# A change to a kernel

A Trainium2 kernel in raw Bass. Each change is traced through the code before it is run; then its result is given, and at the end why.

## The inputs

From the reference program:

~~~python
kernel_name = 'mk_gnn_resnorm_d1_gnn_r64_0eac73'
_drawn_inputs = setup_inputs
def setup_inputs(seed: int=0):
    np.random.seed(seed)
    _w = jnp.asarray
    def _rec_inputs():
        import jax
        import jax.numpy as jnp
        _gk = jax.random.key(seed)
        x = -0.000202 + 1 * jax.random.normal(jax.random.fold_in(_gk, 1), (100000, 128), jnp.float32)
        src = jax.random.randint(jax.random.fold_in(_gk, 2), (50000,), 0, 100000, jnp.int32)
        dst = jnp.minimum((100000 * jax.random.uniform(jax.random.fold_in(_gk, 3), (50000,)) ** 2.0).astype(jnp.int32), 99999)
        _o = jnp.argsort(dst, stable=True)
        src = src[_o]
        dst = dst[_o]
        return (x, src, dst)
    x, src, dst = _rec_inputs()
    def _L0_gnn_setup():
        import jax, jax.numpy as jnp
        import numpy as np
        N_NODES = 50000
        N_EDGES = 12500
        IN_CH = 128
        OUT_CH = 128
        key = jax.random.key(seed)
        k1, k2, k3, k4 = jax.random.split(key, 4)
        x = jax.random.normal(k1, (N_NODES, IN_CH), dtype=jnp.float32)
        edge_index = jax.random.randint(k2, (2, N_EDGES), 0, N_NODES, dtype=jnp.int64)
        W = jax.random.normal(k3, (OUT_CH, IN_CH), dtype=jnp.float32) / np.sqrt(IN_CH)
        b = jax.random.normal(k4, (OUT_CH,), dtype=jnp.float32) * 0.01
        agg_weight = jnp.ones((1,), dtype=jnp.float32)
        return {'x': x, 'edge_index': edge_index, 'W': W, 'b': b, 'agg_weight': agg_weight}
    _L0_gnn_all = _L0_gnn_setup()
    _L0_gnn_in = {k: v for k, v in _L0_gnn_all.items() if k in ('W', 'b', 'agg_weight')}
    del _L0_gnn_all
    return {'x': x, 'src': src, 'dst': dst, 'L0_gnn_W': _L0_gnn_in['W'], 'L0_gnn_b': _L0_gnn_in['b'], 'L0_gnn_agg_weight': _L0_gnn_in['agg_weight']}
def setup_inputs(seed=0):
    import zlib
    import numpy as np
    out = dict(_drawn_inputs(seed))
    spreads = {}
    factors = {'L0_gnn_b': 8.0}
    for name, (base, spread) in spreads.items():
        noise = np.random.default_rng([zlib.crc32(name.encode()), seed]).standard_normal(out[name].shape)
        drawn = base * np.exp(spread * noise) if base else spread * noise
        out[name] = jnp.asarray(drawn.astype(out[name].dtype))
    for name, factor in factors.items():
        out[name] = (out[name] * factor).astype(out[name].dtype)
    return out
~~~

## The kernel

This version passes the check below. Parts that the changes do not touch are left out, as marked.

~~~python
import concourse.bass as bass
from concourse import mybir
from contextlib import ExitStack
def gnn_resnorm_kernel(nc, x, src, dst, W, b, agg_weight, hi_scratch, place_scratch, out, most=128):
    f32, i32 = mybir.dt.float32, mybir.dt.int32
    bf16, f16, f32r = mybir.dt.bfloat16, mybir.dt.float16, mybir.dt.float32r
    ALU, ACT, AX = mybir.AluOpType, mybir.ActivationFunctionType, mybir.AxisListType.X
    P = 128
    N, D = x.shape
    E = src.shape[0]
    GN = 4 * P
    G = N // GN
    PL = (N - G * GN) // 4
    GA = G + 1
    SPAN_BITS, LISTS, TAIL = 14, 67, 152
# ... lines 16 to 20 left out
    NB = len(FIRST)
# ... lines 22 to 38 left out
    def homes(places):
        home, freed, holds, at = [], [], [-1] * places, 0
        for mine in CLASS:
            if at + len(mine) > places:
                at = 0
# ... lines 44 to 49 left out
    LO = 16
    LO_BITS = 4
    HI = -(-(NB + 1) // 8)
    NS = HI * LO // 2
    C = -(-E // P)
    BC = 16
    HC = BC // 2
    B = -(-C // BC)
    CA = B * BC
    KB = 4
    BY_PE = [11] * (B - 2) + [14, C - (B - 1) * BC]
    SCATTERS = C - sum(BY_PE)
    PAD = 1 << 17
    FULL = 1 << 30
    RING = 8
    HOTS = 3
    SHARP = float(1 << 17)
    R = 8
    RO = 4
# ... lines 69 to 77 left out
    EPS = 1e-5
    XG_HOME, XG_FREED = homes(XG)
    XS_HOME, XS_FREED = homes(XS)
    assert HI < 64 and HC == 8 and NS > NB and (GA * GN - 1) * LISTS < 1 << 24 and 1 << LO_BITS == LO and CA <= KB * P and GN == 512 and NB <= 512 and N <= 1 << 17
    ctx = ExitStack()
    with ctx:
        def sb(name, shape, dt=f32):
            return ctx.enter_context(nc.sbuf_tensor(name, shape, dt))
        def sem(name):
            return ctx.enter_context(nc.semaphore(name))
# ... lines 88 to 90 left out
        ones = sb("ones", [P, P])
        ident = sb("ident", [P, P])
        earlier = sb("earlier", [P, P])
        ident_bf = sb("ident_bf", [P, P], bf16)
        ages = sb("ages", [P, 8, P], bf16)
# ... lines 96 to 101 stand in the diff
        part = sb("part", [P, 1])
        part_half = sb("part_half", [P, 1])
        upper_half = sb("upper_half", [P, 1])
        ones_deg = sb("ones_deg", [P, 32], bf16)
        eps = sb("eps", [P, 1])
# ... lines 107 to 111 left out
        b_res = sb("b_res", [P, D])
        b_parts = sb("b_parts", [P, 3, D], bf16)
        b_acc = sb("b_acc", [P, D])
        b_row = sb("b_row", [P, 3])
        b3 = sb("b3", [P, D], bf16)
        xt = sb("xt", [P, R, 4, D])
        src_rows, dst_rows, e0, e1, e2, pos, chunk, bucket = (xt[:, u].bitcast(i32) for u in range(R))
# ... lines 119 to 125 stand in the diff
        word_col = sb("word_col", [P, KB * P, 2])
        w1_col, w2_col = word_col[:, :, 0], word_col[:, :, 1]
        ratio_col = sb("ratio_col", [P, KB * P])
        src_col = sb("src_col", [P, KB * P])
        dst_col = sb("dst_col", [P, KB * P])
        src_idx = sb("src_idx", [P, KB * P], i32)
        dst_idx = sb("dst_idx", [P, KB * P], i32)
        counts = sb("counts", [HI, LO])
        guard = sb("guard", [HI, LO])
        excess = sb("excess", [HI, LO // 2])
        excess_row = sb("excess_row", [1, NS])
        spill_row = sb("spill_row", [1, NS + 1])
        zero_row = sb("zero_row", [1, NS])
        spilled = sb("spilled", [HI, LO // 2])
        head_end = sb("head_end", [HI, LO // 2])
        origin = sb("origin", [P, LO], bf16)
        most_hi = sb("most_hi", [HI, 1])
        most_all = sb("most_all", [P, 1])
        over = sb("over", [P, 1], i32)
        before_now = sb("before_now", [P, 2, 2, (HC + 1) * LO], bf16)
# ... lines 146 to 152 left out
        scattered = sb("scattered", [P, NB, 2])
        turned = turn[:].rearrange("p a k r -> p (a k r)")
# ... lines 155 to 160 left out
        with ExitStack() as sorting:
            def sort_sb(name, shape, dt):
                return sorting.enter_context(nc.sbuf_tensor(name, shape, dt))
# ... lines 164 to 199 left out
        bank = [ctx.enter_context(nc.psum_tensor(f"bank{i}", [P, 512], f32)) for i in range(8)]
        TABLES = bank[0:2]
        PREFIX = bank[2:4]
        SORT = bank[4:6]
        SAME = bank[6:8]
        AGG, OUT, DEG = bank[0:2], bank[2:4] + bank[6:8], bank[4:6]
# ... lines 206 to 211 stand in the diff
        s_w = sem("s_w")
        s_bp = sem("s_bp")
        s_rows = sem("s_rows")
        s_hi_rows = sem("s_hi_rows")
        s_cols = sem("s_cols")
        s_cvt = sem("s_cvt")
        s_hilo = sem("s_hilo")
# ... lines 219 to 226 left out
        s_zero = sem("s_zero")
# ... lines 228 to 245 left out
        s_blank = sem("s_blank")
# ... lines 247 to 256 left out
        s_sel = sem("s_sel")
# ... lines 258 to 266 left out
        s_stats = sem("s_stats")
        s_std = sem("s_std")
# ... lines 269 to 274 stand in the diff
        z_hg = sem("z_hg")
        z_pT = sem("z_pT")
# ... lines 277 to 313 left out
                        stage(g, g % R, g // R)
        assert SHARED == 3 and GA % 2 == 0 and STORE_LAG < R and R % 2 == 0 and AHEAD < LANDS and max(WIDTH) <= GN
# ... lines 316 to 328 stand in the diff
                             ).then_inc(landed, 16)
            sp.dma_start(w_sb[:], W).then_inc(s_w, 16)
            sp.dma_start(b_bc[:], b.rearrange("(o d) -> o d", o=1).broadcast_to([P, D])).then_inc(s_w, 16)
            sp.dma_start(aw[:], agg_weight.rearrange("(o d) -> o d", o=1).broadcast_to([P, 1])).then_inc(s_w, 16)
# ... lines 333 to 335 left out
            def load_rows(k):
                at_least(sp, s_hiT, k - 1)
                for half in range(2):
                    first = (2 * k + half) * (HC * P)
                    sp.dma_start(hi_row[half * 64:half * 64 + 64, k % 2], hi_scratch[first:first + HC * P].rearrange(
                        "(o n) -> o n", o=1).broadcast_to([64, HC * P])).then_inc(s_hrow[k % 2], 16)
            def load_ages(k):
                sp.wait_ge(s_hiT, k + 1)
                sp.dma_start(oh_hiT[HI:HI + 65:64, k % HOTS], ages[HI:HI + 65:64].rearrange("p c e -> p (c e)")
                             ).then_inc(s_ages[k % HOTS], 16)
            load_rows(0)
            load_rows(1)
            blank = place_scratch[0:P * NB].rearrange("(p t) w -> p (t w)", p=P)
            sp.wait_ge(s_blank, 1)
# ... lines 350 to 355 stand in the diff
                at_least(sp, s_h, g - R + 1)
                if g == G:
                    sp.dma_start(xt[0:PL, u], x[G * GN:N, :].rearrange("(p j) d -> p j d", j=4)).then_inc(s_x[u], 16)
# ... lines 359 to 368 stand in the diff
                load_ages(k)
                if X_FROM <= k < X_FROM + STORE_LAG:
                    load(k - X_FROM, k - X_FROM, 0)
            sp.wait_ge(s_scatter, 16 * SCATTERS)
            sp.dma_start(scattered[:].rearrange("p t w -> p (t w)"), blank).then_inc(s_scattered, 16)
            sp.wait_ge(s_over, 1)
            flag = sp.value_load(over[0:1, 0:1], min_val=0, max_val=1)
            with sp.If(flag):
# ... lines 377 to 380 left out
                def pass_group(g, rows, p):
                    sp.wait_ge(z_store, g * 16 + 16)
                    sp.dma_start(h[0:p, 0], rows).then_inc(z_h, 16)
                    sp.wait_ge(z_norm, g + 1)
                    sp.dma_start(rows, h[0:p, 0]).then_inc(z_store, 16)
                with sp.Fori(0, G) as g:
                    pass_group(g, out[bass.ds(g * GN, GN), :].rearrange("(p j) d -> p j d", j=4), P)
                pass_group(G, out[G * GN:N, :].rearrange("(p j) d -> p j d", j=4), PL)
                sp.wait_ge(z_store, G * 16 + 32)
            with sp.Else():
                sp.wait_ge(s_place, C - SCATTERS)
                def store(g, u, n):
# ... lines 393 to 395 left out
                    if g == G:
                        sp.dma_start(out[G * GN:N, :].rearrange("(p j) d -> p j d", j=4), y[0:PL, u]).then_inc(s_st[u], 16)
                    else:
                        sp.dma_start(out[bass.ds(g * GN, GN), :].rearrange("(p j) d -> p j d", j=4), y[:, u]
                                     ).then_inc(s_st[u], 16)
                rounds([(load, 0), (store, STORE_LAG)], STORE_LAG)
                for u in range(R):
# ... lines 403 to 438 stand in the diff
                pool.nop(nofuse=True)
                for i in range(BY_PE[k], BC):
# ... lines 441 to 443 left out
            pool.wait_ge(s_over, 1)
            flag = pool.value_load(over[0:1, 0:1], min_val=0, max_val=1)
# ... lines 446 to 451 stand in the diff
                pool.wait_ge(z_init, 4)
                with pool.Fori(0, C) as c:
# ... lines 454 to 468 left out
            with pool.Else():
# ... lines 470 to 472 left out
                for g in range(GA):
                    for k in CLASS[g]:
# ... lines 475 to 482 left out
                        nc.gpsimd.indirect_dma_start(
                            out=xg[:, XG_HOME[k]], out_offset=None, in_=x,
                            in_offset=bass.IndirectOffsetOnAxis(ap=table[:, k, 0:1], axis=0)
# ... lines 486 to 498 stand in the diff
            turn_rows(bank[2], turn[:, 2])
            for k in range(B):
                pe.wait_ge(s_ohk, k + 1)
                for i in range(BC):
                    last = nc.tensor.matmul(SORT[0][0:HI, 0:LO], hi_of(k, i), lo_of(k, i),
# ... lines 504 to 519 stand in the diff
                return PREFIX[k % 2][half * 64:half * 64 + HI, 0:(HC + 1) * LO]
            def prefix(k):
                at_least(pe, s_bnow, 2 * (k - 1))
                for i in range(HC):
                    left = HC - i
                    for half in range(2):
                        nc.tensor.matmul(counted(k, half)[:, (i + 1) * LO:].rearrange("h (c l) -> h c l", l=LO),
                                         hi_of(k, half * HC + i),
                                         lo_of(k, half * HC + i).unsqueeze(1).broadcast_to([P, left, LO]),
                                         start=(i == 0), stop=False, skip_group_check=True)
            def carry(k, half):
                if half:
                    pe.wait_ge(s_bnow, 2 * k + 1)
                    where, carried = ident_bf[:, 0:HI], before_now[:, k % 2, 0, HC * LO:]
                elif k:
                    pe.wait_ge(s_bnow, 2 * k)
                    where, carried = ident_bf[:, 64:64 + HI], before_now[:, 1 - k % 2, 1, HC * LO:]
                else:
                    pe.wait_ge(s_origin, 2)
                    where, carried = ident_bf[:, 0:HI], origin[:]
                nc.tensor.matmul(counted(k, half).rearrange("h (c l) -> h c l", l=LO), where,
                                 carried.unsqueeze(1).broadcast_to([P, HC + 1, LO]),
                                 start=False, stop=True, skip_group_check=True).then_inc(s_prefix, 1)
            tiles_of = lambda c: range(c % 2 * HC + c // 2 * 4, c % 2 * HC + c // 2 * 4 + 4)
            def same(k, c):
                for both in (c, c + 1):
                    at_least(pe, s_samec, k * 4 + (both - 1))
                for j in range(4):
                    for both in (c, c + 1):
                        one_hot = hot(k, tiles_of(both)[j])[both % 2 * 64:both % 2 * 64 + 64]
                        last = nc.tensor.matmul(SAME[both % 2][:, j * P:(j + 1) * P], one_hot, one_hot,
                                                start=True, stop=True, skip_group_check=True)
                        if j == 3:
                            last.then_inc(s_same, 1)
            def add(k, c):
                pe.wait_ge(s_samec, k * 4 + (c + 1))
                for j, i in enumerate(tiles_of(c)):
                    ranks = SORT[k % 2][:, i * LO:(i + 1) * LO]
                    nc.tensor.matmul(ranks, hot(k, i), before_now[:, k % 2, i // HC, i % HC * LO:(i % HC + 1) * LO],
                                     start=True, stop=False, skip_group_check=True)
# ... lines 560 to 568 stand in the diff
                lo, hi = part
                for i in range(lo, hi):
                    no = before_tile(k, i)
                    pe.wait_ge(s_oh, 2 * no + 2)
                    pe.wait_ge(s_oh2, no + 1)
                    for w, hot in ((0, oh_s1[:, no % RING]), (1, oh_s2[:, no % RING])):
# ... lines 575 to 581 stand in the diff
                if k:
                    place(k - 1, part_of(k, 0))
                carry(k, 1)
# ... lines 585 to 587 left out
                add(k, 0)
# ... lines 589 to 591 left out
                pe.wait_ge(s_bnow, 2 * k + 2)
                add(k, 1)
# ... lines 594 to 600 stand in the diff
            pe.wait_ge(s_samec, 4 * B)
            for _ in range(64):
                nc.tensor.matmul(SAME[0][:], ident_bf[:], ages[:, 0:4].rearrange("p c e -> p (c e)"),
                                 start=True, stop=True, skip_group_check=True)
            pe.wait_ge(s_over, 1)
# ... lines 606 to 611 stand in the diff
                    pe.wait_ge(z_xgT, 2 * c + 2)
                    nc.tensor.matmul(pR, ones[:], diag[:], start=True, stop=True)
# ... lines 614 to 617 left out
            with pe.Else():
                pe.wait_ge(s_decoded, 1)
                def lists_of(g):
                    return [(XG_HOME[k], XS_HOME[k], slice(lo, hi), slice(at, at + hi - lo)) for k, lo, hi, at in PARTS[g]]
                def aggregate(g, u, n):
# ... lines 623 to 627 left out
                    for i, (xg_at, at, cols, nodes) in enumerate(lists):
# ... lines 629 to 632 left out
                        last = nc.tensor.matmul(AGG[q][:, nodes], xl[:, at], sel[:, at, cols],
                                                start=False, stop=(i == len(lists) - 1), skip_group_check=True)
                    last.then_inc(s_sum, 1)
                    if q == 1:
                        at_least(pe, s_degc, g // 2 - 1)
                        even, odd = lists_of(g - 1), lists
                        for i in range(max(len(even), len(odd))):
                            for row, group in ((0, even), (32, odd)):
                                if i < len(group):
                                    xg_at, at, cols, nodes = group[i]
                                    last = nc.tensor.matmul(DEG[g // 2 % 2][row:row + 32, nodes], ones_deg[:], sel[:, at, cols],
                                                            start=(i == 0), stop=(i == len(group) - 1), skip_group_check=True)
                        last.then_inc(s_agg, 2)
                def project(g, u, n):
                    pe.wait_ge(s_aggc, g + 1)
                    nodes = [slice(j * P, (j + 1) * P) for j in range(4)]
                    if u % 2 == 0:
                        pe.wait_ge(s_degc, g // 2 + 1)
                        at_least(pe, s_h, g - 2)
                        for j in range(4):
                            for odd in range(2):
                                rows = slice(odd * 32, odd * 32 + 32)
                                nc.tensor.matmul(OUT[(u + odd) % RO][:, nodes[j]], deg[rows, g // 2 % 2, nodes[j]], b3[rows],
                                                 start=(j == 0), stop=False, skip_group_check=True)
                    for j in range(4):
                        last = nc.tensor.matmul(OUT[u % RO][:, nodes[j]], aggT[:, u % RO, nodes[j]], wT[:], start=False, stop=True,
                                                skip_group_check=True)
                    last.then_inc(s_out, 1)
                rounds([(aggregate, 0), (project, 2)])
        @block.vector
        def _(dve):
            step_no = [0]
            def after(ins):
                step_no[0] += 1
                ins.then_inc(s_bp, 1)
                dve.wait_ge(s_bp, step_no[0])
# ... lines 669 to 674 stand in the diff
            after(V.tensor_scalar(e2, src_rows, 2, P - 1, LSR, AND))
            after(V.tensor_tensor(pos, e0, e1, OR))
            after(V.tensor_tensor(pos, pos, e2, OR))
            after(V.tensor_scalar(bucket, pos, float(LISTS), None, ALU.mult))
            after(V.tensor_scalar(e0, bucket, SPAN_BITS + LO_BITS - 1, None, LSR))
            V.tensor_copy(turn[:, 1], e0).then_inc(s_rows, 1)
            V.tensor_scalar(e1, bucket, SPAN_N - 1, None, AND)
            after(V.tensor_scalar(e2, bucket, SPAN_BITS, LO // 2 - 1, LSR, AND))
            after(V.tensor_scalar(e1, e1, float(TAIL_FROM), None, ALU.is_ge))
            V.scalar_tensor_tensor(turn[:, 2], e2, 2.0, e1, ALU.mult, ALU.add).then_inc(s_rows, 1)
            V.tensor_copy(hi_rows[:], e0).then_inc(s_hi_rows, 1)
            dve.wait_ge(s_cols, 2)
            V.tensor_copy(hi_col[:], bank[1][:]).then_inc(s_hilo, 1)
# ... lines 688 to 694 stand in the diff
                    [P, BC // 2, width, 2])
                digits = lambda width: iota_hi[:, 0:width].unsqueeze(1).broadcast_to([P, BC // 2, width, 2])
                V.tensor_tensor(oh_lo[:, k], pairs(lo_col, LO), digits(LO), ALU.is_equal)
                V.tensor_tensor(oh_hi[:, k], pairs(hi_col, HI), digits(HI), ALU.is_equal).then_inc(s_ohk, 1)
            def hots(k):
                dve.wait_ge(s_hrow[k % 2], 32 * (k // 2) + 32)
# ... lines 701 to 735 stand in the diff
            origins = origin[0:HI].rearrange("h (c two) -> h c two", two=2)
            V.tensor_copy(origins[:, :, 0], spilled[:]).then_inc(s_origin, 1)
            V.tensor_tensor(origins[:, :, 1], spilled[:], heads, ALU.add).then_inc(s_origin, 1)
# ... lines 739 to 754 stand in the diff
            def rank(k, q, hots_some):
                if 1 <= k < B - 1:
                    hots(k + 1)
                hots_some(0, BY_PE[k - 1] if k else 0)
                if k == 1:
                    after(V.reciprocal(ratio_col[:, early:], w1_col[:, early:]))
                    V.tensor_tensor(ratio_col[:, early:], w2_col[:, early:], ratio_col[:, early:], ALU.mult
                                    ).then_inc(s_ratio, 1)
                dve.wait_ge(s_q, k + 1)
                V.tensor_tensor(own[:].rearrange("p (c two) l -> p c two l", two=2),
                                SORT[q][:, 0:BC * LO].rearrange("p (c two l) -> p c two l", two=2, l=LO),
                                oh_lo[:, k].rearrange("p c l two -> p c two l"), ALU.mult).then_inc(s_own, 1)
                dve.wait_ge(s_own, k + 1)
# ... lines 768 to 773 stand in the diff
                V.scalar_tensor_tensor(slot[:, q], place_at[:], float(2 * P - 1), beyond[:], ALU.min, ALU.subtract
                                       ).then_inc(s_slot, 1)
                if k == 0:
                    dve.wait_ge(s_mxT, 1)
                    after(V.tensor_reduce(most_all[:], SORT[1][:, 0:HI], AX, ALU.max))
                    V.tensor_scalar(over[:], most_all[:], float(most), None, ALU.is_gt).then_inc(s_over, 1)
                if k < B - 1:
                    dve.wait_ge(s_slot, 2 * k + 2)
                    V.scalar_tensor_tensor(place_row[:, k], slot[:, q], float(NB), t_now[:, q], ALU.mult, ALU.add
                                           ).then_inc(s_row, 1)
            def spread(k, q, lo, hi):
                dve.wait_ge(s_slot, 2 * k + 2)
                for i in range(lo, hi):
                    no = before_tile(k, i)
                    at_least(dve, s_place, no - RING + 1)
                    V.tensor_scalar(oh_s1[:, no % RING], iota_nb[:, 0:P], slot[:, q, i:i + 1],
                                    w1_col[:, k * BC + i:k * BC + i + 1], ALU.is_equal, ALU.mult).then_inc(s_oh, 1)
                    V.tensor_scalar(oh_t[:, no % RING], iota_nb[:], t_now[:, q, i:i + 1], None, ALU.is_equal).then_inc(s_oh, 1)
            lagging(rank, spread)
            dve.wait_ge(s_over, 1)
            flag = dve.value_load(over[0:1, 0:1], min_val=0, max_val=1)
            dve.wait_ge(s_place, C - SCATTERS)
            dve.wait_ge(s_scattered, 16)
            i1, i2 = tab1.bitcast(i32), tab2.bitcast(i32)
            other1, other2 = (scattered[:, :, w].bitcast(i32) for w in range(2))
            def decode_rows(c):
                V.tensor_tensor(i1[:, c], TABLES[0][:, c].bitcast(i32), other1[:, c], OR)
                after(V.tensor_tensor(i2[:, c], TABLES[1][:, c].bitcast(i32), other2[:, c], OR))
                V.tensor_scalar(emp[:, c], i1[:, c], FULL, FULL, XOR, AND)
                V.tensor_scalar(tabi[:, c], i1[:, c], 8191 << 16, 12, AND, LSR)
                after(V.tensor_scalar(low4[:, c], i2[:, c], 15 << 25, 25, AND, LSR))
                V.tensor_tensor(low4[:, c], low4[:, c], tabi[:, c], OR)
                after(V.tensor_scalar(tabq[:, c], emp[:, c], 30, None, LSR))
                return V.scalar_tensor_tensor(table[:, c, 0], tabq[:, c], part[:], low4[:, c], ALU.mult, ALU.add)
            def decode_nodes(c):
                V.tensor_scalar(emp[:, c], emp[:, c], 20, None, LSR)
                after(V.tensor_scalar(tabi[:, c], i2[:, c], (GN - 1) << 16, 16, AND, LSR))
                return V.tensor_tensor(table[:, c, 1], tabi[:, c], emp[:, c], OR)
# ... lines 812 to 815 left out
            with dve.If(flag):
                dve.wait_ge(z_init, 4)
                with dve.Fori(0, C) as c:
                    mine = src_col[:, bass.ds(c, 1)]
                    V.tensor_copy(now_dst[:], dst_idx[:, bass.ds(c, 1)]).then_inc(z_now, 1)
                    V.tensor_copy(now_src[:], src_idx[:, bass.ds(c, 1)]).then_inc(z_now, 1)
                    dve.wait_ge(z_pT, c + 1)
                    V.tensor_copy(xgT[:], pT).then_inc(z_xgT, 1)
                    V.tensor_scalar(diag[:], ident[:], mine, None, ALU.mult).then_inc(z_xgT, 1)
                    dve.wait_ge(z_msg_ps, c + 1)
                    V.tensor_tensor(msg[:], pM, baw[:], ALU.add).then_inc(z_msg, 1)
# ... lines 827 to 831 left out
                    V.tensor_scalar(skip[:], cnt[:], 1.0, float(1 << 20), ALU.min, ALU.mult).then_inc(z_cnt, 1)
                    dve.wait_ge(z_cnt, 3 * c + 2)
                    V.tensor_tensor(widx[:], skip[:], mine, ALU.add).then_inc(z_cnt, 1)
# ... lines 835 to 837 left out
                    V.tensor_tensor(msg[:], pC, hg[:], ALU.add).then_inc(z_hnew, 1)
                def layernorm(p, g):
                    dve.wait_ge(z_h, 16 * g + 16)
                    hh, qq = h[0:p, 0], xt[0:p, 0]
                    V.tensor_reduce(st[0:p, 0, :], hh, AX, ALU.add).then_inc(z_var, 1)
                    dve.wait_ge(z_var, 5 * g + 1)
                    V.tensor_scalar(st[0:p, 1, :], st[0:p, 0, :], 1.0 / D, None, ALU.mult).then_inc(z_var, 1)
# ... lines 845 to 848 left out
                    V.tensor_tensor(qq, hh, hh, ALU.mult).then_inc(z_sq, 1)
                    dve.wait_ge(z_sq, g + 1)
                    V.tensor_reduce(st[0:p, 2, :], qq, AX, ALU.add).then_inc(z_var, 1)
                    dve.wait_ge(z_var, 5 * g + 4)
                    V.tensor_scalar(st[0:p, 0, :], st[0:p, 2, :], 1.0 / D, EPS, ALU.mult, ALU.add).then_inc(z_var, 1)
# ... lines 854 to 863 left out
            with dve.Else():
                after(decode_nodes(others))
                def select(g, u, n):
                    mine = CLASS[g]
                    into = slice(XS_HOME[mine[0]], XS_HOME[mine[-1]] + 1)
                    rows = slice(XG_HOME[mine[0]], XG_HOME[mine[-1]] + 1)
                    at_least(dve, s_agg, (XS_FREED[g] + 1) // 2 * 2)
                    dve.wait_ge(s_land[g % LANDS], 16 * sum(len(CLASS[i]) for i in range(g % LANDS, g + 1, LANDS)))
                    V.tensor_tensor(rest[:, into], xg[:, rows], top[:, rows, :, 1], ALU.subtract).then_inc(s_upper, 1)
# ... lines 873 to 876 left out
                    V.tensor_tensor(xl[:, into], rest[:, into], middle[:, into, :, 1], ALU.subtract).then_inc(s_lower, 1)
                def add_x(g, u, n):
# ... lines 879 to 881 left out
                    V.tensor_tensor(h[:, u].rearrange("p j d -> p (j d)"), OUT[u % RO][:],
                                    xt[:, u].rearrange("p j d -> p (j d)"), ALU.add).then_inc(s_h, 1)
                def moments(g, u, n):
                    dve.wait_ge(s_h, g + 1)
                    for j in range(0, 4, 2):
                        V.bn_stats(stats[:, u, j:j + 2].rearrange("p two f -> p (two f)"),
                                   h[:, u, j:j + 2].rearrange("p two d -> p d two")).then_inc(s_stats, 1)
# ... lines 889 to 892 left out
                def recentre(g, u, n):
                    if u % 2:
                        dve.wait_ge(s_rstd, g // 2 * 2 + 1)
                        V.scalar_tensor_tensor(shift[:, u - 1:u + 1], stats[:, u - 1:u + 1, :, 1], -1.0, rstd[:, u - 1:u + 1],
                                               ALU.mult, ALU.mult).then_inc(s_rstd, 1)
# ... lines 898 to 904 left out
                def one(stage, g):
# ... lines 906 to 908 left out
                for g in range(lead(0)):
                    one(select, g)
                for g in range(GA + 1):
                    one(add_x, g)
                    for ahead in range(g + lead(g), g + 1 + lead(g + 1)):
                        one(select, ahead)
                    one(moments, g)
                    if g == GA - 1:
                        normalise_rest(g - 2)
                    one(invert, g - 1)
                    one(recentre, g - 1)
                for g in range(GA - 2, GA):
# ... lines 921 to 930 stand in the diff
                q, rows = k % 2, slice(half * 64, half * 64 + HI)
                act.wait_ge(s_prefix, 2 * k + half + 1)
                at_least(act, s_q, k - 1)
                nc.scalar.copy(before_now[rows, q, half], PREFIX[q][rows, 0:(HC + 1) * LO]).then_inc(s_bnow, 1)
            def same(k, c):
                act.wait_ge(s_same, k * 4 + (c + 1))
                nc.scalar.activation(same_hi[:, c].rearrange("p j e -> p (j e)"), SAME[c % 2][:], ACT.Sigmoid,
                                     bias=age_bar[:], scale=SHARP).then_inc(s_samec, 1)
            def second_word(k, part):
                lo, hi = part
# ... lines 941 to 945 left out
                    nc.scalar.activation(oh_s2[:, no % RING], oh_s1[:, no % RING], ACT.Copy, scale=ratio_col[:, k * BC + i:k * BC + i + 1]
                                         ).then_inc(s_oh2, 1)
# ... lines 948 to 958 stand in the diff
                same(k, 2)
                same(k, 3)
            second_word(B - 2, part_of(B - 1, 2))
            second_word(B - 1, (0, BY_PE[B - 1]))
# ... lines 963 to 968 stand in the diff
                with act.Fori(0, G) as g:
                    root(P, g)
                root(PL, G)
            with act.Else():
                def keep_sums(g, u, n):
                    act.wait_ge(s_sum, g + 1)
                    at_least(act, s_out, g - 3)
                    nc.scalar.copy(aggT[:, u % RO], AGG[u % 2][:]).then_inc(s_aggc, 1)
                    if u % 2:
                        act.wait_ge(s_agg, g + 1)
                        nc.scalar.copy(deg[0:64, g // 2 % 2], DEG[g // 2 % 2][0:64]).then_inc(s_degc, 1)
                def spread_of(g, u, n):
                    if u % 2:
                        act.wait_ge(s_stats, 2 * g + 2)
                        nc.scalar.activation(std[:, u - 1:u + 1], stats[:, u - 1:u + 1, :, 2], ACT.Sqrt, bias=eps[:],
# ... lines 984 to 1010 left out
~~~

## The check

Each version is built for the chip and then run in the instruction-level simulator with its race detector on. The run must end, and the outputs must be finite and agree with the reference within bounds. A version can fail by a data race, a semaphore race, a deadlock, NaN or inf, wrong values, a read of memory that it has not written, or a refusal by the build. The simulator fills memory that was never written with NaN and refuses most reads of bytes that still belong to an earlier tile. The race detector takes semaphore waits and drains, with what follows from them, as order. Queue order serves between TensorE's matmuls and transposes, except in the row-tile case below; on another engine it does not order a compute instruction's write after an earlier compute instruction's read, whatever the distance. It also counts as data races, when nothing orders them, two engines on one PSUM bank and 32-partition quadrant, reads included; two matmuls from different row tiles of one tiling mode into one bank and quadrant; and two Pool instructions in which different Q7 cores both read or both write the same 16 partitions, the cores being counted from each operand's start partition. A wait on an engine's compute instruction covers its earlier compute instructions. Most reads of SBUF or PSUM bytes last written under another tensor's name are refused, padding included.

## Change 1, to the kernel above

~~~diff
--- before.py
+++ after.py
@@ -96,6 +96,7 @@
         age_of = sb("age_of", [P, 1])
         age_square = sb("age_square", [P, 1])
         age_bar = sb("age_bar", [P, 1])
+        warm = sb("warm", [P, 1])
         iota_nb = sb("iota_nb", [P, NB], f16)
         iota_win = sb("iota_win", [P, 2 * GN], f16)
         iota_hi = sb("iota_hi", [P, HI, 2], bf16)
@@ -119,7 +120,7 @@
         word1 = sb("word1", [P, KB, P], i32)
         word2 = sb("word2", [P, KB, P], i32)
         hi_rows = sb("hi_rows", [P, KB, P], bf16)
-        turn = sb("turn", [P, 5, KB, P])
+        turn = sb("turn", [P, 6, KB, P])
         t_col = sb("t_col", [P, KB * P])
         hi_col = sb("hi_col", [P, KB * P], bf16)
         lo_col = sb("lo_col", [P, KB * P], bf16)
@@ -206,6 +207,8 @@
         pT, pM, pR, pC = (bank[i][:, 0:P] for i in range(4))
         s_fill = sem("s_fill")
         s_const = sem("s_const")
+        s_late = sem("s_late")
+        s_warm = sem("s_warm")
         s_made = sem("s_made")
         s_src = sem("s_src")
         s_dst = sem("s_dst")
@@ -269,6 +272,8 @@
         s_rstd = sem("s_rstd")
         s_y = sem("s_y")
         s_y_dve = sem("s_y_dve")
+        z_turned = sem("z_turned")
+        z_cols = sem("z_cols")
         z_seed = sem("z_seed")
         z_init = sem("z_init")
         z_xg = sem("z_xg")
@@ -316,13 +321,13 @@
         block = ctx.enter_context(nc.Block())
         @block.sync
         def _(sp):
-            sp.wait_ge(s_fill, 2)
             full = E // (P * P)
             r = (E - full * P * P) // P
             done = (full * P + r) * P
             for rows, arr, landed in ((src_rows, src, s_src), (dst_rows, dst, s_dst)):
                 sp.dma_start(rows[:, 0:full, :], arr[0:full * P * P].rearrange("(k r p) -> r k p", r=P, p=P)
                              ).then_inc(landed, 16)
+                sp.wait_ge(s_fill, 2)
                 sp.dma_start(rows[0:r, full, :], arr[full * P * P:done].rearrange("(r p) -> r p", p=P)
                              ).then_inc(landed, 16)
                 sp.dma_start(rows[r:r + 1, full, 0:E - done], arr[done:E].rearrange("(r p) -> r p", r=1)
@@ -350,6 +355,9 @@
             sp.dma_start(blank, scattered[:].rearrange("p t w -> p (t w)")).then_inc(s_blanked, 16)
             sp.wait_ge(s_excess, 1)
             sp.dma_start(excess_row[:].rearrange("o (h c) -> o h c", h=HI), excess[:]).then_inc(s_excess_row, 16)
+            sp.wait_ge(s_zero, 1)
+            load_ages(0)
+            load_ages(1)
             sp.wait_ge(s_spill, 1)
             sp.dma_start(spilled[:], spill_row[:, 0:NS].rearrange("o (h c) -> o h c", h=HI)).then_inc(s_spilled, 16)
             def load(g, u, n):
@@ -359,10 +367,7 @@
                 else:
                     sp.dma_start(xt[:, u], x[bass.ds(g * GN, GN), :].rearrange("(p j) d -> p j d", j=4)
                                  ).then_inc(s_x[u], 16)
-            sp.wait_ge(s_zero, 1)
             load_rows(2)
-            load_ages(0)
-            load_ages(1)
             for k in range(2, B):
                 if k < B - 1:
                     load_rows(k + 1)
@@ -403,36 +408,35 @@
                     sp.wait_ge(s_st[u], 16 * len(range(u, GA, R)))
         @block.gpsimd
         def _(pool):
-            nc.gpsimd.memset(src_rows, PAD).then_inc(s_fill, 1)
-            nc.gpsimd.memset(dst_rows, PAD).then_inc(s_fill, 1)
-            nc.gpsimd.memset(ones[:], 1.0).then_inc(s_made, 1)
-            nc.gpsimd.memset(scattered[:], 0.0).then_inc(s_blank, 1)
-            nc.gpsimd.iota(iota_hi[:], [[1, HI], [0, 2]], base=0, channel_multiplier=0,
-                           allow_small_or_imprecise_dtypes=True).then_inc(s_const, 1)
+            part_rows = E // (P * P)
+            nc.gpsimd.memset(src_rows[:, part_rows, :], PAD).then_inc(s_fill, 1)
+            nc.gpsimd.memset(dst_rows[:, part_rows, :], PAD).then_inc(s_fill, 1)
             nc.gpsimd.iota(part[:], [[0, 1]], base=0, channel_multiplier=1,
                            allow_small_or_imprecise_dtypes=True).then_inc(s_const, 1)
+            nc.gpsimd.memset(ones[:], 1.0).then_inc(s_made, 1)
             pool.wait_ge(s_made, 1)
             nc.gpsimd.affine_select(out=ident[:], in_=ones[:], compare_op=ALU.is_equal, fill=0.0, base=0,
                                     pattern=[[-1, P]], channel_multiplier=1).then_inc(s_const, 1)
-            nc.gpsimd.affine_select(out=earlier[:], in_=ones[:], compare_op=ALU.is_gt, fill=0.0, base=0,
-                                    pattern=[[-1, P]], channel_multiplier=1).then_inc(s_const, 1)
             nc.gpsimd.iota(iota_nb[:], [[1, NB]], base=0, channel_multiplier=0,
                            allow_small_or_imprecise_dtypes=True).then_inc(s_const, 1)
-            nc.gpsimd.iota(iota_win[:].rearrange("p (a n) -> p a n", a=2), [[0, 2], [1, GN]], base=0, channel_multiplier=0,
+            nc.gpsimd.iota(iota_hi[:], [[1, HI], [0, 2]], base=0, channel_multiplier=0,
                            allow_small_or_imprecise_dtypes=True).then_inc(s_const, 1)
-            nc.gpsimd.memset(eps[:], EPS).then_inc(s_const, 1)
+            pool.wait_ge(s_hilo, 1)
+            nc.gpsimd.memset(scattered[:], 0.0).then_inc(s_blank, 1)
             nc.gpsimd.memset(guard[:], float(P)).then_inc(s_made, 1)
             pool.wait_ge(s_made, 2)
             nc.gpsimd.affine_select(out=guard[:], in_=guard[:], compare_op=ALU.is_equal, fill=0.0, base=-2 * NB,
-                                    pattern=[[1, LO]], channel_multiplier=LO).then_inc(s_const, 1)
-            nc.gpsimd.memset(ones_deg[:], 1.0).then_inc(s_const, 1)
-            nc.gpsimd.memset(zero_row[:], 0.0).then_inc(s_const, 1)
-            nc.gpsimd.memset(origin[:], 0.0).then_inc(s_const, 1)
-            nc.gpsimd.memset(before_now[:], 0.0).then_inc(s_const, 1)
-            pool.wait_ge(s_const, 12)
-            pool.wait_ge(s_cvt, 6)
-            nc.gpsimd.tensor_copy(src_idx[:], src_col[:]).then_inc(z_init, 1)
-            nc.gpsimd.tensor_copy(dst_idx[:], dst_col[:]).then_inc(z_init, 1)
+                                    pattern=[[1, LO]], channel_multiplier=LO).then_inc(s_late, 1)
+            nc.gpsimd.memset(zero_row[:], 0.0).then_inc(s_late, 1)
+            nc.gpsimd.memset(origin[:], 0.0).then_inc(s_late, 1)
+            nc.gpsimd.memset(before_now[:], 0.0).then_inc(s_late, 1)
+            nc.gpsimd.memset(eps[:], EPS).then_inc(s_late, 1)
+            nc.gpsimd.memset(ones_deg[:], 1.0).then_inc(s_late, 1)
+            nc.gpsimd.iota(iota_win[:].rearrange("p (a n) -> p a n", a=2), [[0, 2], [1, GN]], base=0, channel_multiplier=0,
+                           allow_small_or_imprecise_dtypes=True).then_inc(s_late, 1)
+            nc.gpsimd.affine_select(out=earlier[:], in_=ones[:], compare_op=ALU.is_gt, fill=0.0, base=0,
+                                    pattern=[[-1, P]], channel_multiplier=1).then_inc(s_late, 1)
+            pool.wait_ge(s_cvt, 3)
             pool.wait_ge(s_blanked, 16)
             for k in range(B - 1):
                 pool.wait_ge(s_row, k + 1)
@@ -446,6 +450,9 @@
             last_node = pool.to_reg(N - 1)
             with pool.If(flag):
                 pool.wait_ge(s_place, C - SCATTERS)
+                pool.wait_ge(z_cols, 2)
+                nc.gpsimd.tensor_copy(src_idx[:], src_col[:]).then_inc(z_init, 1)
+                nc.gpsimd.tensor_copy(dst_idx[:], dst_col[:]).then_inc(z_init, 1)
                 nc.gpsimd.memset(xg1[:], 0.0).then_inc(z_init, 1)
                 nc.gpsimd.memset(hg[:], 0.0).then_inc(z_init, 1)
                 pool.wait_ge(z_seed, 16)
@@ -486,13 +493,13 @@
                             ).then_inc(s_land[g % LANDS], 16)
         @block.tensor
         def _(pe):
-            pe.wait_ge(s_const, 4)
+            pe.wait_ge(s_const, 2)
             pe.wait_ge(s_w, 48)
             nc.tensor.transpose(bank[7][:, 0:P], w_sb[:], ident[:]).then_inc(s_cols, 1)
-            def turn_rows(to, rows):
+            def turn_rows(to, rows, turned=s_cols):
                 for k in range(KB):
                     last = nc.tensor.transpose(to[:, k * P:(k + 1) * P], rows[:, k, :], ident[:])
-                last.then_inc(s_cols, 1)
+                last.then_inc(turned, 1)
             pe.wait_ge(s_rows, 1)
             turn_rows(bank[1], turn[:, 1])
             pe.wait_ge(s_rows, 2)
@@ -504,16 +511,6 @@
                                             start=(k == 0 and i == 0), stop=(k == B - 1 and i == BC - 1),
                                             skip_group_check=True)
             last.then_inc(s_hist, 1)
-            pe.wait_ge(s_rows, 3)
-            turn_rows(bank[3], word1[:].bitcast(f32))
-            pe.wait_ge(s_rows, 4)
-            turn_rows(bank[2], word2[:].bitcast(f32))
-            turn_rows(bank[0], turn[:, 0])
-            pe.wait_ge(s_rows, 6)
-            turn_rows(bank[6], turn[:, 3])
-            turn_rows(bank[1], turn[:, 4])
-            pe.wait_ge(s_zero, 1)
-            pe.wait_ge(s_cvt, 6)
             def hot(k, i):
                 return oh_hiT[:, k % HOTS, i % HC * P:(i % HC + 1) * P]
             def counted(k, half):
@@ -560,9 +557,7 @@
                     last = nc.tensor.matmul(ranks, same_hi[:, c, j], lo_of(k, i), start=False, stop=True,
                                             skip_group_check=True)
                 return last
-            def ahead(k):
-                prefix(k)
-                carry(k, 0)
+            def first_same(k):
                 pe.wait_ge(s_ages[k % HOTS], 16 * (k // HOTS) + 16)
                 same(k, 0)
             def place(k, part):
@@ -575,7 +570,19 @@
                         last = nc.tensor.matmul(TABLES[w][:, 0:NB], hot, oh_t[:, no % RING], start=(no == 0),
                                                 stop=False, skip_group_check=True)
                     last.then_inc(s_place, 1)
-            ahead(0)
+            pe.wait_ge(s_hilo, 2)
+            prefix(0)
+            pe.wait_ge(s_rows, 3)
+            turn_rows(bank[0], word1[:].bitcast(f32))
+            pe.wait_ge(s_rows, 4)
+            turn_rows(bank[1], word2[:].bitcast(f32))
+            pe.wait_ge(s_cvt, 1)
+            first_same(0)
+            pe.wait_ge(s_rows, 5)
+            turn_rows(bank[5], turn[:, 0])
+            pe.wait_ge(s_late, 4)
+            carry(0, 0)
+            pe.wait_ge(s_cvt, 4)
             pe.wait_ge(s_mx, 1)
             nc.tensor.matmul(SORT[1][:, 0:HI], most_wide[:], ident[0:HI, 0:HI], start=True, stop=True).then_inc(s_mxT, 1)
             for k in range(B):
@@ -594,7 +601,9 @@
                 add(k, 2)
                 add(k, 3).then_inc(s_q, 1)
                 if k < B - 1:
-                    ahead(k + 1)
+                    prefix(k + 1)
+                    carry(k + 1, 0)
+                    first_same(k + 1)
                 if k:
                     place(k - 1, part_of(k, 2))
             place(B - 1, (0, BY_PE[B - 1]))
@@ -606,6 +615,9 @@
             flag = pe.value_load(over[0:1, 0:1], min_val=0, max_val=1)
             with pe.If(flag):
                 pe.wait_ge(s_decoded, 1)
+                pe.wait_ge(s_warm, 3)
+                turn_rows(bank[6], turn[:, 4], z_turned)
+                turn_rows(bank[7], turn[:, 5], z_turned)
                 with pe.Fori(0, C) as c:
                     pe.wait_ge(z_xg, 16 * c + 16)
                     nc.tensor.transpose(pT, xg1[:], ident[:]).then_inc(z_pT, 1)
@@ -669,6 +681,19 @@
             V = nc.vector
             LSR, LSL, AND, OR, XOR = (ALU.logical_shift_right, ALU.logical_shift_left, ALU.bitwise_and,
                                       ALU.bitwise_or, ALU.bitwise_xor)
+            dve.wait_ge(s_const, 1)
+            after(V.tensor_scalar(upper_half[:], part[:], 64.0, -64.0, ALU.is_ge, ALU.mult))
+            V.tensor_tensor(part_half[:], part[:], upper_half[:], ALU.add)
+            after(V.tensor_scalar(age_of[:], part[:], 0.5 / P, 0.5, ALU.mult, ALU.add))
+            after(V.scalar_tensor_tensor(age_square[:], age_of[:], 0.25 / P, age_of[:], ALU.add, ALU.mult))
+            V.tensor_scalar(age_bar[:], age_square[:], -SHARP, -SHARP, ALU.mult, ALU.add)
+            dve.wait_ge(s_const, 3)
+            V.tensor_copy(ident_bf[:], ident[:])
+            V.tensor_scalar(ages[:], iota_nb[:, 0:P].unsqueeze(1).broadcast_to([P, HC, P]), 0.5 / P, 0.5, ALU.mult, ALU.add
+                            ).then_inc(s_zero, 1)
+            picks = lambda part: ident[:, 0:64].rearrange("p (two r) -> p two r", two=2)[:, :, part]
+            for one in range(3):
+                V.tensor_reduce(b_row[:, one:one + 1], picks(one), AX, ALU.add)
             dve.wait_ge(s_src, 48)
             V.tensor_scalar(e0, src_rows, 3, 7, AND, LSL)
             V.tensor_scalar(e1, src_rows, (1 << 18) - GN, None, AND)
@@ -688,7 +713,7 @@
             dve.wait_ge(s_cols, 3)
             V.tensor_copy(lo_col[:], bank[2][:]).then_inc(s_hilo, 1)
             dve.wait_ge(s_hilo, 2)
-            dve.wait_ge(s_const, 12)
+            dve.wait_ge(s_const, 4)
             for k in range(B):
                 cols = slice(k * BC, (k + 1) * BC)
                 pairs = lambda column, width: column[:, cols].rearrange("p (c two) -> p c two", two=2).unsqueeze(2).broadcast_to(
@@ -701,35 +726,27 @@
                 at_least(dve, s_q, k - HOTS + 1)
                 V.tensor_scalar(oh_hiT[:, k % HOTS], hi_row[:, k % 2], part_half[:], None, ALU.is_equal).then_inc(s_hiT, 1)
             dve.wait_ge(s_dst, 48)
-            V.tensor_scalar(e2, dst_rows, 4, 16, LSR, LSL)
-            V.tensor_scalar(upper_half[:], part[:], 64.0, -64.0, ALU.is_ge, ALU.mult)
+            after(V.tensor_scalar(e2, dst_rows, 4, 16, LSR, LSL))
+            V.tensor_scalar(word1[:], e2, FULL, None, OR).then_inc(s_rows, 1)
+            hots(0)
+            hots(1)
+            dve.wait_ge(s_late, 4)
             dve.wait_ge(s_hist, 1)
             after(V.tensor_tensor(counts[:], SORT[0][0:HI, 0:LO], guard[:], ALU.add))
             heads, tails = (counts[:].rearrange("h (c two) -> h c two", two=2)[:, :, i] for i in range(2))
             V.scalar_tensor_tensor(excess[:], heads, -float(P), tails, ALU.add, ALU.add).then_inc(s_excess, 1)
-            V.tensor_scalar(word1[:], e2, FULL, None, OR).then_inc(s_rows, 1)
-            V.tensor_scalar(chunk, bucket, SPAN_BITS, None, LSR)
             V.tensor_scalar(e0, pos, GN - 1, 16, AND, LSL)
             after(V.tensor_scalar(e1, dst_rows, 15, 25, AND, LSL))
-            V.tensor_copy(turn[:, 0], chunk)
             after(V.tensor_scalar(e0, e0, FULL, None, OR))
             V.tensor_tensor(word2[:], e0, e1, OR).then_inc(s_rows, 1)
-            V.tensor_copy(turn[:, 3], src_rows).then_inc(s_rows, 1)
-            V.tensor_copy(turn[:, 4], dst_rows).then_inc(s_rows, 1)
-            V.tensor_copy(ident_bf[:], ident[:])
-            V.tensor_tensor(part_half[:], part[:], upper_half[:], ALU.add)
-            V.tensor_scalar(ages[:], iota_nb[:, 0:P].unsqueeze(1).broadcast_to([P, HC, P]), 0.5 / P, 0.5, ALU.mult, ALU.add)
-            after(V.tensor_scalar(age_of[:], part[:], 0.5 / P, 0.5, ALU.mult, ALU.add))
-            after(V.scalar_tensor_tensor(age_square[:], age_of[:], 0.25 / P, age_of[:], ALU.add, ALU.mult))
-            V.tensor_scalar(age_bar[:], age_square[:], -SHARP, -SHARP, ALU.mult, ALU.add).then_inc(s_zero, 1)
             after(V.memset(spill_row[:, 0:1], 0.0))
             dve.wait_ge(s_excess_row, 16)
             V.tensor_tensor_scan(spill_row[:, 1:NS + 1], excess_row[:], zero_row[:], 0.0, ALU.add, ALU.max
                                  ).then_inc(s_spill, 1)
-            hots(0)
-            hots(1)
+            after(V.tensor_scalar(chunk, bucket, SPAN_BITS, None, LSR))
+            V.tensor_copy(turn[:, 0], chunk).then_inc(s_rows, 1)
             early = 4 * BC
-            dve.wait_ge(s_cvt, 4)
+            dve.wait_ge(s_cvt, 3)
             after(V.reciprocal(ratio_col[:, 0:early], w1_col[:, 0:early]))
             V.tensor_tensor(ratio_col[:, 0:early], w2_col[:, 0:early], ratio_col[:, 0:early], ALU.mult).then_inc(s_ratio, 1)
             dve.wait_ge(s_spilled, 16)
@@ -739,16 +756,12 @@
             after(V.tensor_tensor(head_end[:], spilled[:], heads, ALU.add))
             after(V.tensor_reduce(most_hi[:], head_end[:], AX, ALU.max))
             V.tensor_scalar(most_wide[:], ones[0:HI], most_hi[:], None, ALU.mult).then_inc(s_mx, 1)
+            dve.wait_ge(s_w, 48)
             after(V.tensor_scalar(baw[:], b_bc[:], aw[:], None, ALU.mult))
             after(V.tensor_copy(b_parts[:, 0], baw[:]))
             after(V.tensor_tensor(b_res[:], baw[:], b_parts[:, 0], ALU.subtract))
             after(V.tensor_copy(b_parts[:, 1], b_res[:]))
-            after(V.tensor_tensor(b_acc[:], b_res[:], b_parts[:, 1], ALU.subtract))
-            after(V.tensor_copy(b_parts[:, 2], b_acc[:]))
-            picks = lambda part: ident[:, 0:64].rearrange("p (two r) -> p two r", two=2)[:, :, part]
-            after(V.tensor_reduce(b_row[:, 0:1], picks(0), AX, ALU.add))
-            after(V.tensor_reduce(b_row[:, 1:2], picks(1), AX, ALU.add))
-            after(V.tensor_reduce(b_row[:, 2:3], picks(2), AX, ALU.add))
+            after(V.tensor_tensor(b_parts[:, 2], b_res[:], b_parts[:, 1], ALU.subtract))
             after(V.tensor_scalar(b_acc[:], b_parts[:, 0], b_row[:, 0:1], None, ALU.mult))
             after(V.scalar_tensor_tensor(b_res[:], b_parts[:, 1], b_row[:, 1:2], b_acc[:], ALU.mult, ALU.add))
             after(V.scalar_tensor_tensor(b3[:], b_parts[:, 2], b_row[:, 2:3], b_res[:], ALU.mult, ALU.add))
@@ -768,6 +781,8 @@
                 V.tensor_reduce(place_at[:], own[:], AX, ALU.add).then_inc(s_place_at, 1)
                 dve.wait_ge(s_place_at, k + 1)
                 V.tensor_scalar(beyond[:], place_at[:], float(P), float(P), ALU.is_ge, ALU.mult).then_inc(s_beyond, 1)
+                if k == 0:
+                    dve.wait_ge(s_cvt, 4)
                 V.scalar_tensor_tensor(t_now[:, q], place_at[:], float(P), t_col[:, k * BC:(k + 1) * BC], ALU.is_ge, ALU.add
                                        ).then_inc(s_slot, 1)
                 dve.wait_ge(s_beyond, k + 1)
@@ -921,10 +936,15 @@
                     normalise_rest(g)
         @block.scalar
         def _(act):
+            act.wait_ge(s_made, 1)
+            nc.scalar.activation(warm[:], ones[:, 0:1], ACT.Sigmoid).then_inc(s_warm, 1)
             act.wait_ge(s_cols, 1)
             nc.scalar.activation(wT[:], bank[7][:, 0:P], ACT.Copy, scale=aw[:]).then_inc(s_cvt, 1)
-            for turned_back, (column, turned) in enumerate(((w1_col, bank[3]), (w2_col, bank[2]), (t_col[:], bank[0]),
-                                                            (src_col[:], bank[6]), (dst_col[:], bank[1]))):
+            act.wait_ge(s_src, 48)
+            nc.scalar.copy(turn[:, 4], src_rows).then_inc(s_warm, 1)
+            act.wait_ge(s_dst, 48)
+            nc.scalar.copy(turn[:, 5], dst_rows).then_inc(s_warm, 1)
+            for turned_back, (column, turned) in enumerate(((w1_col, bank[0]), (w2_col, bank[1]))):
                 act.wait_ge(s_cols, 4 + turned_back)
                 nc.scalar.copy(column, turned[:]).then_inc(s_cvt, 1)
             def before(k, half):
@@ -948,11 +968,15 @@
             for k in range(B):
                 if k > 1:
                     second_word(k - 2, part_of(k - 1, 2))
-                before(k, 0)
                 if k:
+                    before(k, 0)
                     second_word(k - 1, part_of(k, 0))
                 same(k, 0)
                 same(k, 1)
+                if k == 0:
+                    act.wait_ge(s_cols, 6)
+                    nc.scalar.copy(t_col[:], bank[5][:]).then_inc(s_cvt, 1)
+                    before(k, 0)
                 before(k, 1)
                 if k:
                     second_word(k - 1, part_of(k, 1))
@@ -963,6 +987,9 @@
             act.wait_ge(s_over, 1)
             flag = act.value_load(over[0:1, 0:1], min_val=0, max_val=1)
             with act.If(flag):
+                for column, turned, at in ((src_col, bank[6], 1), (dst_col, bank[7], 2)):
+                    act.wait_ge(z_turned, at)
+                    nc.scalar.copy(column[:], turned[:]).then_inc(z_cols, 1)
                 def root(p, g):
                     act.wait_ge(z_var, 5 * g + 5)
                     nc.scalar.activation(st[0:p, 3, :], st[0:p, 0, :], ACT.Sqrt).then_inc(z_std, 1)
~~~

### Trace

1. Hunks in order.
- `warm` added, [P,1].
- `turn` grows from 5 to 6 slots, 2 KiB per partition.
- New semaphores `s_late`, `s_warm`, `z_turned`, `z_cols`.
- SP: `sp.wait_ge(s_fill, 2)` moves behind the first row DMA; `load_ages(0)`, `load_ages(1)` and the `s_zero` wait move ahead of `s_spill`.
- Pool: the fills shrink to one row, `s_const` counts 4, eight constants go to `s_late`, `s_cvt` 6 becomes 3, `src_idx`/`dst_idx` move into the If.
- PE: word1 goes to bank 0, word2 to bank 1, turn[:,0] to bank 5; `prefix(0)`, `first_same(0)` and `carry(0, 0)` are split; the src/dst turns move into the If (banks 6, 7).
- DVE: constants first, `hots(0)` and `hots(1)` earlier, chunk later, bias arithmetic shorter.
- ACT: warm-up, `turn[:, 4]` and `turn[:, 5]`, `t_col` after two `same` calls, column copies in the If.

2. Row fills. E = 50000, so full = 3, r = 6, done = 49920 and 80 are left. The early DMA writes `rows[:, 0:full, :]`, rows 0 to 2; Pool's memset writes only index `part_rows` = 3. Bytes are disjoint. The two partial DMAs into row 3 follow `s_fill` 2, so a reader waiting `s_src` 48 also has the memset behind it. Every byte of the four rows is written.

3. `s_const` is now part 1, ident 2, iota_nb 3, iota_hi 4. PE reads ident after 2. DVE reads part after 1, ident and iota_nb after 3, and iota_hi after `dve.wait_ge(s_const, 4)`. All incremented by Pool alone, so no other increment can meet these waits.

4. DVE constants. `upper_half` is closed by `after` before `part_half`; `age_of` and `age_square` likewise. `part_half`, `ident_bf` and `b_row` have no immediate wait, but the later `after(V.tensor_tensor(pos, e0, e1, OR))` waits on a later DVE instruction and so covers them. Is `age_bar` safe for ACT? It precedes the `s_zero` increment; SP waits `s_zero`, its ages DMA raises `s_ages`, PE waits that and raises `s_same`, and ACT waits `s_same`. The chain is complete.

5. Numbering. `s_rows`: turn1 1, turn2 2, word1 3, word2 4, turn0 5. `s_cols`: wT 1, turn1 2, turn2 3, word1 4, word2 5, turn0 6. `s_cvt`: wT 1, w1 2, w2 3, t_col 4. ACT waits 4, 5 and 6 on `s_cols`; Pool needs w1 and w2 and waits `s_cvt` 3; DVE waits `s_cvt` 4 before `t_now` at k = 0. Each matches.

6. PSUM banks.
- Bank 2: `lo_col` was read from it; PE waits `s_hilo` 2 before `prefix(0)`.
- Bank 1: the `hi_col` read is covered by the same wait.
- Bank 7: ACT's wT read is covered by `pe.wait_ge(s_cvt, 1)` before SAME.
- Bank 5: ACT's t_col read is covered by `pe.wait_ge(s_cvt, 4)` before the mxT matmul.
- Banks 0 and 1: the TABLES writes come after that same wait.

Does splitting `prefix(0)` from `carry(0, 0)` harm the sum? The Trainium skill's PSUM page says a first matmul clears bits over its own bank and quadrants. The turns between them go to banks 0, 1 and 5 and SAME to 6 and 7, so bank 2 keeps its bits.

7. Deadlock trace at the start.
- Pool waits `s_hilo` 1, which DVE raises after `s_cols` 2; then it fills `scattered` and the four `s_late` items with no SP dependence.
- SP's `load_rows(0)` and `load_rows(1)` precede its `s_blank` wait, so DVE's `hots(0)` and `hots(1)` run.
- DVE passes `s_late` 4 and `s_hist`, raises `s_excess` and word2; SP then issues excess_row and both age loads (`s_hiT` is 2 by then).
- PE gets `s_rows` 4, `s_ages`, then `s_rows` 5 after DVE's scan.
- ACT does w1, w2, `same(0,0)`, `same(0,1)`, t_col, `before(0,0)`. PE needs `s_origin` 2 for carry; DVE needs only `s_cvt` 3 and `s_spilled` for it. PE then gets `s_cvt` 4 and `s_mx`.

No cycle appears in this start. For k ≥ 1 the order prefix, carry, first_same equals the old `ahead`.

8. Scratch reuse. e2 was last read by the turn2 write; DVE's `s_cols` 3 wait comes through PE's `s_rows` 2. e0's earlier readers precede `s_hilo` 2. `bucket` and `pos` still hold their values when word2 and chunk read them. Does ACT's read of `src_rows` race with SP's later loads into `xt`? Those loads sit in the loop from k = 2, behind `s_hiT` 3; hots(2) follows DVE's `s_cvt` 3, which ACT raises after both turn copies. That read-then-write is ordered.

9. `origin` and `before_now` are third and fourth in `s_late`; DVE and PE both wait 4. ACT's first write of `before_now` follows `s_prefix`, raised after PE's wait. `guard` and `zero_row` are covered likewise. `aw` and `b_bc` have the new `dve.wait_ge(s_w, 48)`.

10. The last four `s_late` items, eps, ones_deg, iota_win, earlier, have no wait above 4 in the printed code, and the removed Pool `s_const` 12 wait did cover them. Is there another order? Pool issues the scatter DMAs later in its program; SP waits `s_scatter`, then reads back to `s_scattered`, which DVE waits before decoding; gathers add `s_land`. `s_scatter` and `s_land` are increments of DMAs that Pool issues after the constants. If a wait on such a DMA covers Pool's earlier instructions, as the check states for an engine's instruction, then iota_win is ordered for DVE, ones_deg for PE and eps for ACT through `s_decoded` and the stages after it. If the DMA's completion were taken apart from its issuer's compute, a race would remain. The lines where `sel` is made are left out. The GPSIMD page warns that consecutive Pool instructions are not a barrier between cores, so this is the weakest order in the version.

11. If branch. PE waits `s_warm` 3, turns slots 4 and 5, ACT copies after `z_turned`, Pool waits `z_cols` 2 and then raises `z_init` to 4. Whether views of `turned` reach slots 4 or 5 is left out.

12. Legality and space. `b_parts[:, 2]` takes a bf16 result of an fp32 subtraction, rounded as the old copy was. ACT copies of int32 rows to fp32 hold indices below 2^24. `turn` grows 2 KiB; the total cannot be formed.

13. No certain fault was found. The riskiest access is DVE's use of iota_win, with eps and ones_deg, closed by `sp.wait_ge(s_scatter, 16 * SCATTERS)` and `dve.wait_ge(s_scattered, 16)` if these cover the issuer's earlier work. A pass is expected, with a data race there as the likeliest failure.

Verdict before the run: it passes the check (chance of passing: 68 in 100).

### Result

The version failed with a data race.

~~~text
RaceCondition: Single-core race (core 0)
READ(iota_win) without proper synchronization with prior op WRITE(iota_win) which is Pool instruction #21, but this READ is only synchronized with Pool instructions through #18.
Prior Instruction I-1051 :  PL Iota out=[dt.float16@iota_win_set:[[1024, 128], [1, 1024]]] pattern=[[0, 2], [1, 512]] base=0 channel_multiplier=0  update:S[s_late]++1
Current Instruction I-13806 : DVE TensorScalarPtr out=[dt.bfloat16@sel_set:[[9552, 128], [1, 397]]] in=[dt.float16@iota_win_set+360:[[1024, 128], [1, 397]], dt.int32@table_set+1:[[822, 128], [1, 1]]] op0=AluOpType.is_equal reverse0=False op1=AluOpType.bypass reverse1=False apply_transpose=False is_tensor_scalar_addr=False is_scalar_tensor_tensor=False is_tensor_tensor_scan=False negate_second_output=False  update:S[s_sel]++1
~~~

## Trying a fix

Step 10 found it: Pool #21 fills `iota_win`, the seventh `s_late` increment; DVE's `s_late` 4 reaches only #18, `before_now`. The scatter chain orders nothing further. One DVE wait for 8 covers `iota_win` and, through DVE's later semaphores, `eps`, `ones_deg` and likely `earlier`.

~~~diff
--- before.py
+++ after.py
@@ -810,4 +810,5 @@
             dve.wait_ge(s_place, C - SCATTERS)
             dve.wait_ge(s_scattered, 16)
+            dve.wait_ge(s_late, 8)
             i1, i2 = tab1.bitcast(i32), tab2.bitcast(i32)
             other1, other2 = (scattered[:, :, w].bitcast(i32) for w in range(2))
~~~

Eight Pool instructions raise `s_late`, all before the scatters, so the wait can be met and no cycle forms. It stands ahead of the decode and of `sel`. ACT reads `eps` after `s_stats`, which DVE raises later; PE reads `ones_deg` with `sel`, likely behind `s_sel` or `s_decoded`. The remaining risk is a reader in a left-out line, or a second race that this one hid. No space is added. Chance of passing: 82 in 100.

The patched version passed the check.

The run confirms that the DVE wait for 8 closes the `iota_win` race; the patched version was not run on a chip. The patch cures the fault: DVE now waits for the instruction that writes `iota_win` before it reads it. `ones_deg` and `eps` rest on chains from DVE. "likely behind `s_sel` or `s_decoded`" and "likely `earlier`" are guesses at left-out lines. Direct waits on `s_late` after PE's and ACT's `s_over` wait would order `ones_deg` and `eps` without those chains, but would not replace DVE's wait for `iota_win`.

## Why change 1 failed

Before the change, `dve.wait_ge(s_const, 12)` ordered DVE after all twelve constants. The rule follows from the message: a wait on a DMA's completion does not order the reader after its issuer's earlier compute, unless the issuer waited for that compute, or drained, first.

Whether a chip would return stale bytes here is not shown. By the DMA page of the Trainium skill, the completion tells that the DMA's own data has landed, and that alone does not tell that Pool's fill of `iota_win` has finished.

The trace in hindsight. Step 10 found the place, and step 13 named it the likeliest failure but still expected a pass. Step 10 rests on "If a wait on such a DMA covers Pool's earlier instructions, as the check states for an engine's instruction". The check says that of an engine's compute instruction; its reach to a DMA's completion was assumed. The DMA page has the transfer run on separate engines, with a semaphore saying only that its data has landed.

Step 10 names only one of the lost protections: "the removed Pool `s_const` 12 wait did cover them". That wait stood before the scatters, so their completion carried the constants with it; in the failing version Pool waits for none of the last four before it issues them. Step 10 does not mention the direct order, DVE's own wait for 12, whose replacements are `s_const` 4 and `s_late` 4.

Step 10 had counted the increments and found no wait above 4, so the verdict hung on that assumption alone, and the message refutes it. Step 10 named `eps` and `ones_deg` beside it; in the patched version they are ordered through DVE's semaphores, with no wait of PE's or ACT's own.

To carry over. When a change splits constants over a new semaphore, match each constant's increment number with a wait of at least that value, or with a wait on a later compute instruction of the same engine, in the order leading to each reader. Do not count the completion of a DMA issued later by the same engine as that wait, unless the engine itself waited for the constant, or drained, before issuing it.
